# A change to a kernel

A Trainium2 kernel in raw Bass. Each change is traced through the code before it is run; then its result is given, and at the end why.

## The inputs

From the reference program:

~~~python
kernel_name = 'mk_recurrent_d1_jaxref_r8_135a6a'
_drawn_inputs = setup_inputs
def setup_inputs(seed: int=0):
    np.random.seed(seed)
    _w = jnp.asarray
    def _L0_attn_setup():
        import jax, jax.numpy as jnp
        import numpy as np
        NH = 16
        key = jax.random.key(seed)
        ks = jax.random.split(key, 5)
        B, T, D = (2, 256, 256)
        scale = 0.02
        return {'x': jax.random.normal(ks[0], (B, T, D), dtype=jnp.float32), 'Wq': jax.random.normal(ks[1], (D, D), dtype=jnp.float32) * scale, 'Wk': jax.random.normal(ks[2], (D, D), dtype=jnp.float32) * scale, 'Wv': jax.random.normal(ks[3], (D, D), dtype=jnp.float32) * scale, 'Wo': jax.random.normal(ks[4], (D, D), dtype=jnp.float32) * scale}
    _L0_attn_in = _L0_attn_setup()
    def _L0_ffn_setup():
        import jax, jax.numpy as jnp
        import numpy as np
        DIM = 256
        HID = 704
        ZERO_POINT = 128.0
        def _qlinear(x, wq, scale):
            W = (wq.astype(jnp.float32) - ZERO_POINT) * scale[:, None]
            return jnp.einsum('bsd,hd->bsh', x, W)
        key = jax.random.key(seed)
        ks = jax.random.split(key, 7)
        B, S = (4, 256)
        sg = jax.random.uniform(ks[1], (HID,)) * (0.02 / np.sqrt(DIM)) + 0.0001
        su = jax.random.uniform(ks[3], (HID,)) * (0.02 / np.sqrt(DIM)) + 0.0001
        sd = jax.random.uniform(ks[5], (DIM,)) * (0.02 / np.sqrt(HID)) + 0.0001
        return {'x': jax.random.normal(ks[0], (B, S, DIM), dtype=jnp.float32), 'wq_gate': jax.random.randint(ks[2], (HID, DIM), 0, 32, dtype=jnp.int32), 's_gate': sg, 'wq_up': jax.random.randint(ks[4], (HID, DIM), 0, 32, dtype=jnp.int32), 's_up': su, 'wq_down': jax.random.randint(ks[6], (DIM, HID), 0, 32, dtype=jnp.int32), 's_down': sd}
    _L0_ffn_in = _L0_ffn_setup()
    _d = {'L0_attn_x': _L0_attn_in['x'], 'L0_attn_Wq': _L0_attn_in['Wq'], 'L0_attn_Wk': _L0_attn_in['Wk'], 'L0_attn_Wv': _L0_attn_in['Wv'], 'L0_attn_Wo': _L0_attn_in['Wo'], 'L0_ffn_wq_gate': _L0_ffn_in['wq_gate'], 'L0_ffn_s_gate': _L0_ffn_in['s_gate'], 'L0_ffn_wq_up': _L0_ffn_in['wq_up'], 'L0_ffn_s_up': _L0_ffn_in['s_up'], 'L0_ffn_wq_down': _L0_ffn_in['wq_down'], 'L0_ffn_s_down': _L0_ffn_in['s_down']}
    _x0 = _d['L0_attn_x']
    _d['L0_attn_x'] = jax.random.normal(jax.random.fold_in(jax.random.key(seed), 1), (4, 512, 256), dtype=_x0.dtype)
    del _x0
    return _d
def setup_inputs(seed=0):
    import zlib
    import numpy as np
    out = dict(_drawn_inputs(seed))
    spreads = {}
    factors = {'L0_attn_Wq': 8.0,
     'L0_attn_Wk': 8.0,
     'L0_attn_Wv': 8.0,
     'L0_attn_Wo': 8.0,
     'L0_ffn_s_gate': 8.0,
     'L0_ffn_s_up': 8.0,
     'L0_ffn_s_down': 8.0}
    for name, (base, spread) in spreads.items():
        noise = np.random.default_rng([zlib.crc32(name.encode()), seed]).standard_normal(out[name].shape)
        drawn = base * np.exp(spread * noise) if base else spread * noise
        out[name] = jnp.asarray(drawn.astype(out[name].dtype))
    for name, factor in factors.items():
        out[name] = (out[name] * factor).astype(out[name].dtype)
    return out
~~~

## The kernel

This version passes the check below. Parts that the changes do not touch are left out, as marked.

~~~python
from contextlib import ExitStack
import concourse.bass as bass
from concourse import mybir
ALU = mybir.AluOpType
ACT = mybir.ActivationFunctionType
F32 = mybir.dt.float32
F32R = mybir.dt.float32r
BF16 = mybir.dt.bfloat16
I32 = mybir.dt.int32
P = 128
B, T, D = 4, 512, 256
NH, HD = 16, 16
HID = 704
KD = D // P
TT = T // P
HT = -(-HID // P)
HIDP = HT * P
GH = 4
NG = NH // GH
HH = NH // 2
# ... lines 21 to 26 stand in the diff
SCALE = float(HD) ** -0.5
NEG = -1e38
LOWEST = -3e38
MAGIC = float(0x5F3759DF)
NEWTON = 4
LN_STEPS = 2 * TT + 3 + 3 * NEWTON
SM0, SM1, ST0, ST1, BZ, GA, GB, MI = range(8)
# ... lines 34 to 39 stand in the diff
    return ring[(SLOTS * g + k) % 4] if g < 2 else ring[k % 3]
def slot_blocks(k):
    if k < GH:
        return [(k, 0, 0)]
# ... lines 44 to 46 left out
SLOT_OF = {(a, j): (k, c) for k in range(SLOTS) for a, j, c in slot_blocks(k)}
def max_blocks(k):
    return [(a, TT - 1 - j, c) for a, j, c in slot_blocks(k)]
def build(nc, x, wqkvT, woT, wgT, wuT, wdT, sg, su, sd, out):
    with ExitStack() as ctx:
        def sb(name, shape, dt=F32):
            return ctx.enter_context(nc.sbuf_tensor(name, shape, dt))
        def sem(name):
            return ctx.enter_context(nc.semaphore(name))
        ps = ctx.enter_context(nc.psum_tensor("ps", [P, 8, 512], F32))
        qp = sb("qp", [P, NH, T], F32R)
        kp = sb("kp", [P, NH, T], F32R)
# ... lines 59 to 65 left out
        woh = sb("woh", [P, KD, D], F32R)
# ... lines 67 to 71 left out
        hh = sb("hh", [P, HT, T], F32R)
# ... lines 73 to 76 left out
        zc = zbuf[:, 1, :]
        lc = zbuf[:, 2, :]
        rl = sb("rl", [P, RC])
        zh = sb("zh", [P, 2, T], F32R)
# ... lines 81 to 92 left out
        nw = sb("nw", [P, 4, TT])
        nwi = sb("nwi", [P, 2, TT], I32)
        sgt = sb("sgt", [P, 3, HT])
        hsg = sb("hsg", [P, HT])
        qk_dram = nc.dram_tensor("qk_scratch", [2, 2, HH, 2, HD, T], F32, kind="Internal").ap()
        z_dram = nc.dram_tensor("z_scratch", [NG, P, T], F32, kind="Internal").ap()
        rl_dram = nc.dram_tensor("rl_scratch", [2, HH, T], F32, kind="Internal").ap()
        zero_dram = nc.dram_tensor("zero_scratch", [2, HH, T], F32, kind="Internal").ap()
        x_loaded = sem("x_loaded")
        wqkv_loaded, wo_loaded, gu_loaded, wd_loaded = map(
            sem, ("wqkv_loaded", "wo_loaded", "gu_loaded", "wd_loaded"))
        sc_loaded, sd_loaded, zero_stored = map(sem, ("sc_loaded", "sd_loaded", "zero_stored"))
        qk_stored = [sem(f"qk_stored_{c}") for c in range(4)]
        pack_loaded = [sem("pack_loaded_a"), sem("pack_loaded_b")]
        c_loaded = sem("c_loaded")
        z_stored = sem("z_stored")
        l_loaded = [sem("l_loaded_a"), sem("l_loaded_b")]
        rl_stored = sem("rl_stored")
        z_loaded = [sem("z_loaded_a"), sem("z_loaded_b")]
        res_loaded, out_stored = sem("res_loaded"), sem("out_stored")
        consts, pool_step, gu_float, wd_float = map(sem, ("consts", "pool_step", "gu_float", "wd_float"))
        qp_zero, kp_zero, kp_ones, dve_const = map(sem, ("qp_zero", "kp_zero", "kp_ones", "dve_const"))
        hi_done, lo_done, sc_step = map(sem, ("hi_done", "lo_done", "sc_step"))
        ln_step, xn_done, xt_ready, xhi_done, xlo_done = map(
            sem, ("ln_step", "xn_done", "xt_ready", "xhi_done", "xlo_done"))
        qk_ready, qhi_done, qlo_done, v_ready, v_done = map(
            sem, ("qk_ready", "qhi_done", "qlo_done", "v_ready", "v_done"))
        gu_ready, tanh_done, gate_done, h_done, hhi_done, hlo_done = map(
            sem, ("gu_ready", "tanh_done", "gate_done", "h_done", "hhi_done", "hlo_done"))
        f_ready, f_done, fth_done, u_done = map(sem, ("f_ready", "f_done", "fth_done", "u_done"))
        sm_ready, max_done, cn_done, ct_ready, ct_copied = map(
            sem, ("sm_ready", "max_done", "cn_done", "ct_ready", "ct_copied"))
        st_ready, exp_done, mask_done, pv_done, z_copied = map(
            sem, ("st_ready", "exp_done", "mask_done", "pv_done", "z_copied"))
        rl_done, zn_done, zhi_done, o_ready, o_used, out_done = map(
            sem, ("rl_done", "zn_done", "zhi_done", "o_ready", "o_used", "out_done"))
        zlo_done = [sem("zlo_done_a"), sem("zlo_done_b")]
        stage = [act[:], xn[:].rearrange("p i d -> p (i d)").rearrange("p (s n) -> p s n", s=2)] * 2
        flat = pt[:].rearrange("p s n -> p (s n)")
        n_qkv, n_o, n_gu = KD * 3 * D, KD * D, 2 * KD * HIDP
        raw_qkv = flat[:, 0:n_qkv]
        raw_o = flat[:, n_qkv:n_qkv + n_o]
        raw_gu = flat[:, n_qkv + n_o:n_qkv + n_o + n_gu]
        raw_d = zbuf[:].rearrange("p a n -> p (a n)")
        def first(b):
            return isinstance(b, int) and b == 0
        def last(b):
            return isinstance(b, int) and b == B - 1
        def carry(engine, register):
            engine.reg_alu(register, register, 1, ALU.bitwise_or)
        block = ctx.enter_context(nc.Block())
        @block.sync
        def _(sp):
            sp.dma_start(xin[:], x[0].rearrange("(i p) d -> p i d", p=P)).then_inc(x_loaded, 16)
            sp.dma_start(raw_qkv.rearrange("p (k n) -> p k n", k=KD),
                         wqkvT.rearrange("(k p) n -> p k n", p=P)).then_inc(wqkv_loaded, 16)
            g4 = raw_gu.bitcast(I32).rearrange("p (w k n) -> p w k n", w=2, k=KD)
            sp.dma_start(g4[:, 0], wgT.rearrange("(k p) n -> p k n", p=P)).then_inc(gu_loaded, 16)
            sp.dma_start(g4[:, 1], wuT.rearrange("(k p) n -> p k n", p=P)).then_inc(gu_loaded, 16)
            sp.dma_start(raw_o.rearrange("p (k n) -> p k n", k=KD),
                         woT.rearrange("(k p) n -> p k n", p=P)).then_inc(wo_loaded, 16)
# ... lines 154 to 168 stand in the diff
                sp.wait_ge(z_stored, 16 * (NG * b + g + 1))
            def load_z(b, g):
                half, part = g // 2, 64 * (g % 2)
                if g == 0 and not first(b):
# ... lines 173 to 176 left out
                sp.dma_start(zbuf[part:part + 64, 1, :], rows[:, 0:HD, :]).then_inc(z_loaded[half], 16)
            def load_sums(b, half):
                if half == 1:
                    sp.wait_ge(rl_stored, 16 * (2 * b + 1))
                elif not first(b):
                    sp.wait_ge(rl_stored, 32 * b)
                sums = z_dram[2 * half:2 * half + 2].rearrange("g (a r) (d c) -> (g a) r d c", a=GH, c=RC)
                sp.dma_start(rl[:], sums[:, HD, :, :]).then_inc(l_loaded[half], 16)
            def rl_trip(b, half):
                sp.wait_ge(rl_done, 2 * b + half + 1)
                sp.dma_start(rl_dram[half], rl[:]).then_inc(rl_stored, 16)
                sp.wait_ge(rl_stored, 16 * (2 * b + half + 1))
                sp.dma_start(lc, rl_dram[half].rearrange("h (o n) -> h o n", o=1).to_broadcast([HH, HD, T])
                             ).then_inc(z_loaded[half], 16)
            def c_rows(b, g):
                sp.wait_ge(ct_copied, NG * b + g + 1)
                sp.dma_start(qp[ROWC:ROWC + 2, GH * g:GH * (g + 1), :].bitcast(F32),
                             ctr[:].bitcast(F32)).then_inc(c_loaded, 16)
            def store_out(b, p):
                sp.wait_ge(out_done, 2 * b + p + 1)
                sp.dma_start(out[b].rearrange("(i p) d -> p i d", p=P)[:, 2 * p:2 * p + 2, :],
# ... lines 198 to 213 stand in the diff
                    load_sums(b - 1, 1)
                stack(b, 1)
                if not first(b):
                    load_z(b - 1, 2)
# ... lines 218 to 220 left out
                if first(b):
                    sp.wait_ge(xn_done, TT)
# ... lines 223 to 226 left out
                sp.dma_start(xin[:], x[B - 1 if last(b) else b + 1].rearrange("(i p) d -> p i d", p=P)
# ... lines 228 to 230 left out
                store_z(b, 0)
                load_z(b, 0)
                c_rows(b, 3)
                store_z(b, 1)
                load_z(b, 1)
                load_sums(b, 0)
                if not last(b):
# ... lines 238 to 246 stand in the diff
                batch(b)
            batch(B - 1)
            store_z(B - 1, 3)
            load_sums(B - 1, 1)
            load_z(B - 1, 2)
            load_z(B - 1, 3)
            rl_trip(B - 1, 1)
            store_out(B - 1, 0)
            store_out(B - 1, 1)
            sp.wait_ge(out_stored, 32 * B)
        @block.tensor
        def _(pe):
# ... lines 259 to 262 left out
            def transpose_x(b):
                pe.wait_ge(xn_done, TT * (b + 1))
                if not first(b):
                    pe.wait_ge(max_done, NG * SLOTS * b)
                for k in range(KD):
                    for i in range(TT):
                        last = nc.tensor.transpose(ps[:, SM0 + k, i * P:(i + 1) * P],
                                                   xn[:, i, k * P:(k + 1) * P], ident[:])
                    last.then_inc(xt_ready, 1)
            def project_qk(b, c):
                if c == 0:
                    pe.wait_ge(xlo_done, KD * (b + 1))
                    if first(b):
                        pe.wait_ge(hi_done, 1)
                        pe.wait_ge(lo_done, 1)
                if c == 2:
                    pe.wait_ge(qlo_done, 4 * b + 1)
                col = (c % 2) * D + (c // 2) * P
                for k in range(KD):
                    mm = split3(ps[:, QK_BANKS[c], :], wh[:, k, col:col + P], wl[:, k, col:col + P],
                                xh[:, k, :], xl[:, k, :], k == 0, k == KD - 1)
                mm.then_inc(qk_ready, 1)
            def project_v(b):
                for n in range(2):
                    for i in (2 * n, 2 * n + 1):
                        for k in range(KD):
                            rows = slice(i * P, (i + 1) * P)
                            dst = ps[:, ST0 + n, (i % 2) * D:(i % 2 + 1) * D]
                            last = split3(dst, xh[:, k, rows], xl[:, k, rows], wh[:, k, 2 * D:], wl[:, k, 2 * D:],
                                          k == 0, k == KD - 1)
                    last.then_inc(v_ready, 1)
            def gate_up(b, m, between=None):
                banks = (GA, GB) if m % 2 == 0 else (MI, BZ)
                if m == 0 and first(b):
                    pe.wait_ge(hi_done, 4)
# ... lines 298 to 300 left out
                if m == 1 and not first(b):
                    pe.wait_ge(f_done, TT * b)
                if m >= 2:
                    pe.wait_ge(h_done, HT * b + m - 1)
                cols = slice(m * P, (m + 1) * P)
                for w in range(2):
                    if w == 1 and m == 0 and not first(b):
                        pe.wait_ge(exp_done, NG * SLOTS * b)
                    if w == 1 and m == 1 and not first(b):
                        pe.wait_ge(z_copied, NG * b)
                    if w == 1 and m == HT - 1:
                        pe.wait_ge(ct_copied, NG * b + 1)
                    for k in range(KD):
                        last = split3(ps[:, banks[w], :], guh[:, w, k, cols], gul[:, w, k, cols],
                                      xh[:, k, :], xl[:, k, :], k == 0, k == KD - 1)
                        if between and (w, k) != (1, 1):
                            between(2 * w + k)
                last.then_inc(gu_ready, 1)
                if between:
                    between(3)
# ... lines 321 to 328 stand in the diff
                if g == 0 and k == 2:
                    pe.wait_ge(v_done, 2 * b + 2)
                if g == 1 and k in (6, 7) and not first(b):
                    pe.wait_ge(o_used, 2 * (b - 1) + k - 5)
                if g == 2 and k == 2:
                    pe.wait_ge(h_done, HT * b + 5)
                depth = len(MAX_RING[g // 2])
                if g < 2 and n >= depth:
                    pe.wait_ge(max_done, NG * SLOTS * b + n - depth + 1)
                if g >= 2 and (g, k) != (2, 2):
                    before = {0: (g - 1, 6 if g == 2 else 9), 1: (g - 1, 7 if g == 2 else 7), 2: (g - 1, 8)}
                    pg, pk = before[k] if k < depth else (g, k - depth)
                    pe.wait_ge(max_done, NG * SLOTS * b + SLOTS * pg + pk + 1)
                for a, i, c in max_blocks(k):
                    h, w = GH * g + a, (i + 1) * P
                    last = nc.tensor.matmul(ps[:, max_bank(g, k), c:c + w], qp[:, h, i * P:(i + 1) * P],
                                            kp[:, h, 0:w], start=True, stop=True)
                last.then_inc(sm_ready, 1)
            def transpose_c(b, g):
                pe.wait_ge(cn_done, 2 * (NG * b + g + 1))
                if g < 2:
                    pe.wait_ge(h_done, HT * b + (4 if g == 0 else HT))
                else:
                    pe.wait_ge(f_done, TT * b + g - 1)
                dst = ps[:, BZ, 0:P] if g == 0 else ps[:, MI, 0:P]
                nc.tensor.transpose(dst, cn[:], ident[:]).then_inc(ct_ready, 1)
            def project_out(b, over_maxima=True):
                for half in range(2):
                    pe.wait_ge(zlo_done[half], b + 1)
                if over_maxima:
                    pe.wait_ge(max_done, NG * SLOTS * (b + 1) + 14)
                for n in range(2):
                    for i in (2 * n, 2 * n + 1):
                        rows = slice(i * P, (i + 1) * P)
                        for k in range(2):
                            dst = ps[:, SM0 + n, (i % 2) * D:(i % 2 + 1) * D]
                            last = split3(dst, zh[:, k, rows], zl[:, k, rows], woh[:, k, :], wol[:, k, :],
                                          k == 0, k == 1)
                    last.then_inc(o_ready, 1)
            def scores_slot(b, g, k):
# ... lines 369 to 371 left out
                if n == 0:
                    pe.wait_ge(h_done, HT * b + 5)
                elif n < 3:
                    pe.wait_ge(max_done, NG * SLOTS * b + 2 * SLOTS - 2 + n)
                else:
                    pe.wait_ge(exp_done, NG * SLOTS * b + n - 2)
                blocks = slot_blocks(k)
                for a, j, c in blocks:
                    h = GH * g + a
                    last = nc.tensor.matmul(ps[:, ST_RING[n % 3], c:c + T - j * P], kp[:, h, j * P:(j + 1) * P],
                                            qp[:, h, j * P:], start=True, stop=True)
                last.then_inc(st_ready, 1)
            def values(b, g, js, stage):
                if js[0] == 0 and g == 0:
                    pe.wait_ge(h_done, HT * (b + 1))
                elif js[0] == 0:
                    pe.wait_ge(z_copied, NG * b + g)
                pe.wait_ge(mask_done, SLOTS * (NG * b + g) + (4, 8, 10)[stage])
                for j in js:
                    for a in range(GH):
                        k, c = SLOT_OF[a, j]
                        last = nc.tensor.matmul(ps[32 * a:32 * a + HD + 1, BZ, j * P:],
                                                vt[:, j, GH * g + a, :], pt[:, k, c:c + T - j * P],
                                                start=(j == 0), stop=(j == 2))
                last.then_inc(pv_done, 1)
            def project_down(b, i, ms):
                if ms[0] == 0 and i == 0:
                    pe.wait_ge(hlo_done, HT * (b + 1))
                    if first(b):
                        pe.wait_ge(hi_done, 5)
                        pe.wait_ge(lo_done, 5)
                elif ms[0] == 0:
                    pe.wait_ge(f_done, TT * b + i)
                if ms[0] == 0 and i + 1 < NG:
                    pe.wait_ge(ct_copied, NG * b + i + 2)
                rows = slice(i * P, (i + 1) * P)
                for m in ms:
                    mm = split3(ps[:, MI, 0:D], hh[:, m, rows], hl[:, m, rows], wdh[:, m, :], wdl[:, m, :],
                                m == 0, m == HT - 1)
                if ms[-1] == HT - 1:
                    mm.then_inc(f_ready, 1)
            def batch(b):
# ... lines 414 to 418 left out
                gate_up(b, 0, None if first(b) else last_values)
                project_v(b)
                for m in range(1, HT):
                    gate_up(b, m, lambda q: maxima_slot(b, *TILE_SLOTS[m][q]))
                    if m == HT - 2:
                        if not first(b):
                            project_out(b - 1)
                        transpose_c(b, 0)
                for g in range(NG):
                    for k in range(SLOTS):
                        scores_slot(b, g, k)
                        if g + 2 < NG:
                            maxima_slot(b, g + 2, k)
                        if g and k == 1:
# ... lines 433 to 444 stand in the diff
            pe.wait_ge(consts, 2)
            transpose_x(0)
            for c in range(4):
                project_qk(0, c)
            batch(0)
            with pe.Fori(1, B - 1) as b:
                batch(b)
            batch(B - 1)
            values(B - 1, 3, (1, 3), 1)
            values(B - 1, 3, (2,), 2)
            project_out(B - 1, over_maxima=False)
        @block.scalar
# ... lines 457 to 464 stand in the diff
                    nc.scalar.copy(guh[:, w].rearrange("p k n -> p (k n)"),
                                   raw_gu[:, w * KD * HIDP:(w + 1) * KD * HIDP]).then_inc(hi_done, 1)
            def split_x(b):
                for k in range(KD):
                    act_e.wait_ge(xt_ready, KD * b + k + 1)
                    if k == 0 and not first(b):
                        act_e.wait_ge(v_ready, 2 * b)
                        act_e.wait_ge(gu_ready, HT * b)
                    nc.scalar.copy(xh[:, k, :], ps[:, SM0 + k, :]).then_inc(xhi_done, 1)
            def chunk_hi(b, c):
                act_e.wait_ge(qk_ready, 4 * b + c + 1)
                if c < 2 and not first(b):
                    act_e.wait_ge(pack_loaded[0], 80 * b)
                    act_e.wait_ge(pack_loaded[1], 80 * b)
                if c == 0 and not first(b):
                    act_e.wait_ge(hlo_done, HT * b)
                if c == 1:
                    act_e.wait_ge(xt_ready, KD * (b + 1))
                if c >= 2:
                    act_e.wait_ge(qk_stored[c - 2], 32 * (b + 1))
                nc.scalar.copy(stage[c][:, 0, :].bitcast(F32R), ps[:, QK_BANKS[c], :]).then_inc(qhi_done, 1)
            def store_qk(b, c):
# ... lines 487 to 492 stand in the diff
                if g or not first(b):
                    act_e.wait_ge(c_loaded, 16 * (n - 1))
                src = ps[0:32, BZ, 0:P] if g == 0 else ps[0:32, MI, 0:P]
                nc.scalar.copy(ctr[:], src).then_inc(ct_copied, 1)
            def copy_z(b, g):
                act_e.wait_ge(pv_done, 3 * (NG * b + g + 1))
                if g or not first(b):
                    act_e.wait_ge(z_stored, 16 * (NG * b + g))
                nc.scalar.copy(zs, ps[:, BZ, :]).then_inc(z_copied, 1)
            def ffn_tanh(b, i):
                act_e.wait_ge(f_done, TT * b + i + 1)
                if i or not first(b):
                    act_e.wait_ge(u_done, TT * b + i)
                nc.scalar.activation(fth[:], u[:, i, :], ACT.Tanh, scale=0.5).then_inc(fth_done, 1)
            def batch(b):
                if not first(b):
                    ffn_tanh(b - 1, TT - 1)
                    copy_z(b - 1, NG - 1)
                for m in range(HT):
                    if m == 1:
                        for n in range(2):
                            act_e.wait_ge(v_ready, 2 * b + n + 1)
                            nc.scalar.copy(vt[:, 2 * n:2 * n + 2, :, 0:HD],
                                           ps[:, ST0 + n, :].rearrange("p (i h d) -> p i h d", i=2, d=HD)
                                           ).then_inc(v_done, 1)
                    if m == HT - 1:
                        copy_c(b, 0)
                    act_e.wait_ge(gu_ready, HT * b + m + 1)
                    if m >= 2:
                        act_e.wait_ge(hlo_done, HT * b + m - 1)
                    if m == 0:
                        act_e.wait_ge(qk_stored[2], 32 * (b + 1))
                    if m == 0 and first(b):
                        act_e.wait_ge(sc_step, 1)
# ... lines 527 to 532 stand in the diff
                    act_e.wait_ge(lo_done, 5)
                for g in range(NG):
                    for k in range(SLOTS):
                        act_e.wait_ge(st_ready, SLOTS * (NG * b + g) + k + 1)
                        if k in (0, 4, 8) and not (first(b) and g == 0):
                            act_e.wait_ge(pv_done, 3 * (NG * b + g) - 2 + k // 4)
                        nc.scalar.activation(pt[:, k, :], ps[:, ST_RING[(SLOTS * g + k) % 3], :], ACT.Exp,
# ... lines 540 to 546 left out
                        if g == 3 and not last(b):
                            if k == 0:
                                split_x(b + 1)
                            if k in (3, 5, 7, 9):
                                chunk_hi(b + 1, (k - 3) // 2)
                            if k in (5, 7, 9):
                                store_qk(b + 1, (k - 5) // 2)
# ... lines 554 to 559 stand in the diff
                chunk_hi(0, c)
                if c:
                    store_qk(0, c - 1)
            store_qk(0, 3)
            batch(0)
            with act_e.Fori(1, B - 1) as b:
                batch(b)
# ... lines 567 to 572 stand in the diff
            pool.reg_mov(spare, 1)
            nc.gpsimd.memset(ident[:], 0.0).then_inc(pool_step, 1)
            nc.gpsimd.memset(tri[:], 0.0).then_inc(pool_step, 1)
            pool.wait_ge(pool_step, 2)
            nc.gpsimd.affine_select(out=ident[:], in_=ident[:], compare_op=ALU.not_equal, fill=1.0, base=0,
                                    pattern=[[-1, P]], channel_multiplier=1).then_inc(consts, 1)
# ... lines 579 to 612 stand in the diff
                if first(b):
                    pool.wait_ge(wd_loaded, 16)
                    nc.gpsimd.tensor_scalar(raw_d, raw_d.bitcast(I32), -ZERO_POINT, 1.0, ALU.add, ALU.mult).then_inc(wd_float, 1)
                for g in range(NG):
                    for k in range(SLOTS):
                        pool.wait_ge(exp_done, SLOTS * (NG * b + g) + k + 1)
# ... lines 619 to 621 left out
                        carry(pool, spare)
# ... lines 623 to 626 left out
            with pool.Fori(1, B - 1) as b:
                batch(b)
            batch(B - 1)
            split_z(B - 1, 0)
            split_z(B - 1, 1)
            pool.wait_ge(consts, spare)
        @block.vector
        def _(dve):
            spare = dve.alloc_register("dve_spare")
            dve.reg_mov(spare, 1)
            nc.vector.memset(u[0:HD, :, :], 1.0).then_inc(dve_const, 1)
            nc.vector.memset(vt[:, :, :, HD:HD + 1], 1.0).then_inc(dve_const, 1)
            nc.vector.memset(cn[:], 0.0).then_inc(dve_const, 1)
            def newton(b):
                s = [LN_STEPS * b]
                def step(ins, wait=True):
                    s[0] = s[0] + 1
                    ins.then_inc(ln_step, 1)
                    if wait:
                        dve.wait_ge(ln_step, s[0])
                dve.wait_ge(x_loaded, 16 * (b + 1))
                if not first(b):
                    dve.wait_ge(qk_stored[3], 32 * b)
                for i in range(TT):
                    step(nc.vector.bn_stats(stats[:, i, :], xin[:, i, :]), i == TT - 1)
                carry(dve, spare)
                for i in range(TT):
                    step(nc.vector.bn_aggr(mv[:, i, :], stats[:, i, :]), i == TT - 1)
                v, y, t = nw[:, 0, :], nw[:, 1, :], nw[:, 2, :]
                step(nc.vector.tensor_scalar(v, mv[:, :, 1], EPS, None, ALU.add))
                step(nc.vector.tensor_scalar(nwi[:, 0, :], v.bitcast(I32), 1, None, ALU.logical_shift_right))
                step(nc.vector.tensor_scalar(y.bitcast(I32), nwi[:, 0, :], -1.0, MAGIC, ALU.mult, ALU.add))
                for _ in range(NEWTON):
                    step(nc.vector.tensor_tensor(t, y, y, ALU.mult))
                    step(nc.vector.scalar_tensor_tensor(t, t, -0.5, v, ALU.mult, ALU.mult))
                    step(nc.vector.scalar_tensor_tensor(y, t, 1.5, y, ALU.add, ALU.mult))
                for i in range(TT):
                    nc.vector.tensor_scalar(xn[:, i, :], xin[:, i, :], mv[:, i, 0:1], nw[:, 1, i:i + 1],
                                            ALU.subtract, ALU.mult).then_inc(xn_done, 1)
# ... lines 666 to 672 left out
            def invert_sums(b, half):
                if half or not first(b):
                    dve.wait_ge(zn_done, 2 * b + half)
                dve.wait_ge(l_loaded[half], 16 * (b + 1))
                nc.vector.reciprocal(rl[:], rl[:]).then_inc(rl_done, 1)
            def norm_z(b, half):
                dve.wait_ge(z_loaded[half], 48 * (b + 1))
                nc.vector.tensor_tensor(zc, zc, lc, ALU.mult).then_inc(zn_done, 1)
            def hidden(b, m):
                gbank, ubank = (GA, GB) if m % 2 == 0 else (MI, BZ)
                a = act[:, m % 2, :]
                n = HT * b + m + 1
                dve.wait_ge(tanh_done, n)
                nc.vector.scalar_tensor_tensor(a, a, 1.0, ps[:, gbank, :], ALU.add, ALU.mult).then_inc(gate_done, 1)
                dve.wait_ge(gate_done, n)
                nc.vector.scalar_tensor_tensor(a, ps[:, ubank, :], sgt[:, 2, m:m + 1], a,
                                               ALU.mult, ALU.mult).then_inc(h_done, 1)
            def maxima(b, g, k):
                dve.wait_ge(sm_ready, SLOTS * (NG * b + g) + k + 1)
# ... lines 692 to 694 left out
                for a, i, c in max_blocks(k):
# ... lines 696 to 698 left out
                    last = nc.vector.tensor_tensor_reduce(s, s, tri[:, T - w:], 1.0, LOWEST, ALU.add, ALU.max,
                                                          mx[:, n:n + 1])
                last.then_inc(max_done, 1)
            def negate(b, g):
                n = NG * b + g + 1
                dve.wait_ge(max_done, SLOTS * n)
                if g or not first(b):
                    dve.wait_ge(ct_ready, n - 1)
                nc.vector.tensor_scalar(cn[:, 0:UNITS].bitcast(F32R), mx[:], -1.0, None, ALU.mult).then_inc(cn_done, 1)
                dve.wait_ge(cn_done, 2 * n - 1)
                nc.vector.scalar_tensor_tensor(cn[:, UNITS:2 * UNITS], mx[:], -1.0, cn[:, 0:UNITS],
                                               ALU.mult, ALU.subtract).then_inc(cn_done, 1)
            def finish(b):
                for n in range(2):
                    k = 2 * b + n + 1
                    dve.wait_ge(o_ready, k)
                    un = u[:, 2 * n:2 * n + 2, :]
                    nc.vector.scalar_tensor_tensor(un, ps[:, SM0 + n, :].rearrange("p (i d) -> p i d", i=2), 0.5, un,
                                                   ALU.mult, ALU.mult).then_inc(o_used, 1)
                    dve.wait_ge(o_used, k)
                    yield_wait(b, n)
                    nc.vector.tensor_tensor(xin[:, 2 * n:2 * n + 2, :], xin[:, 2 * n:2 * n + 2, :], un,
                                            ALU.add).then_inc(out_done, 1)
            def yield_wait(b, n):
                if n == 0:
                    if isinstance(b, int) and b == B - 1:
                        dve.wait_ge(x_loaded, 16 * (B + 1))
                    else:
                        dve.wait_ge(res_loaded, 16 * (b + 1))
            def scale_f(b, i):
                dve.wait_ge(f_ready, TT * b + i + 1)
# ... lines 730 to 736 stand in the diff
            def gate_f(b, i):
                dve.wait_ge(fth_done, TT * b + i + 1)
                nc.vector.scalar_tensor_tensor(u[:, i, :], fth[:], 1.0, u[:, i, :],
                                               ALU.add, ALU.mult).then_inc(u_done, 1)
            def split_x(b):
                for k in range(KD):
                    dve.wait_ge(xhi_done, KD * b + k + 1)
                    nc.vector.tensor_tensor(xl[:, k, :], ps[:, SM0 + k, :], xh[:, k, :].bitcast(F32),
                                            ALU.subtract).then_inc(xlo_done, 1)
            def chunk_lo(b, c):
                dve.wait_ge(qhi_done, 4 * b + c + 1)
                nc.vector.tensor_tensor(stage[c][:, 1, :].bitcast(F32R), ps[:, QK_BANKS[c], :], stage[c][:, 0, :],
                                        ALU.subtract).then_inc(qlo_done, 1)
            def batch(b):
# ... lines 751 to 772 stand in the diff
                                            wdh[:].rearrange("p m n -> p (m n)").bitcast(F32),
                                            ALU.subtract).then_inc(lo_done, 1)
                for g in range(NG):
                    for k in range(SLOTS):
# ... lines 777 to 781 left out
                            gate_f(b, g - 1)
                    if g + 2 < NG:
                        negate(b, g + 2)
                    if g == 2 and not last(b):
# ... lines 786 to 807 stand in the diff
                chunk_lo(0, c)
            dve.wait_ge(sc_loaded, 32)
            nc.vector.tensor_scalar(hsg[:], sgt[:, 0, :], 0.5, None, ALU.mult).then_inc(sc_step, 1)
            dve.wait_ge(sc_step, 1)
            nc.vector.tensor_tensor(sgt[:, 2, :], hsg[:], sgt[:, 1, :], ALU.mult).then_inc(sc_step, 1)
            dve.wait_ge(sc_step, 2)
            dve.wait_ge(dve_const, 3)
            batch(0)
            with dve.Fori(1, B - 1) as b:
                batch(b)
            dve.wait_ge(consts, spare)
            batch(B - 1)
            scale_f(B - 1, TT - 1)
            gate_f(B - 1, TT - 1)
            norm_z(B - 1, 0)
            invert_sums(B - 1, 1)
            norm_z(B - 1, 1)
# ... lines 825 to 849 left out
~~~

## The check

Each version is built for the chip and then run in the instruction-level simulator with its race detector on. The run must end, and the outputs must be finite and agree with the reference within bounds. A version can fail by a data race, a semaphore race, a deadlock, NaN or inf, wrong values, a read of memory that it has not written, or a refusal by the build. The simulator fills memory that was never written with NaN and refuses most reads of bytes that still belong to an earlier tile.

## Change 1, to the kernel above

~~~diff
--- before.py
+++ after.py
@@ -21,6 +21,7 @@
 UNITS = GH * TT
 SLOTS = 10
 RC = T // HD
+Z_TILES = (0, 3)
 ROWC = 3 * HD
 EPS = 1e-5
 ZERO_POINT = 128.0
@@ -34,6 +35,7 @@
 MAX_RING = ((SM0, SM1, ST0, ST1), (SM0, SM1, GA))
 ST_RING = (GB, ST0, ST1)
 QK_BANKS = (GA, SM0, GA, SM1)
+QK_SLOTS = (2, 4, 6, 8)
 TILE_SLOTS = {m: [divmod(4 * (m - 1) + q, SLOTS) for q in range(4)] for m in range(1, HT)}
 def max_bank(g, k):
     ring = MAX_RING[g // 2]
@@ -154,15 +156,17 @@
             sp.dma_start(sgt[:, 0, :], sg).then_inc(sc_loaded, 16)
             sp.dma_start(sgt[:, 1, :], su).then_inc(sc_loaded, 16)
             sp.dma_start(sdb[:], sd.rearrange("(a d) -> a d", a=1).to_broadcast([P, D])).then_inc(sd_loaded, 16)
+            sp.dma_start(raw_d.bitcast(I32).rearrange("p (m n) -> p m n", m=HT),
+                         wdT.rearrange("(m p) n -> p m n", p=P)).then_inc(wd_loaded, 16)
             sp.wait_ge(qp_zero, 1)
             sp.dma_start(zero_dram, qp[64:66, 0:HH, :].bitcast(F32)).then_inc(zero_stored, 16)
-            sp.wait_ge(kp_zero, 1)
             sp.wait_ge(dve_const, 1)
-            sp.dma_start(kp[ROWC:ROWC + 2, :, :].bitcast(F32), u[0:HD, :, :]).then_inc(kp_ones, 16)
-            sp.dma_start(raw_d.bitcast(I32).rearrange("p (m n) -> p m n", m=HT),
-                         wdT.rearrange("(m p) n -> p m n", p=P)).then_inc(wd_loaded, 16)
             sp.wait_ge(zero_stored, 16)
-            sp.wait_ge(kp_ones, 16)
+            def k_ones(half):
+                sp.wait_ge(qp_zero, half + 1)
+                sp.wait_ge(kp_zero, half + 1)
+                sp.dma_start(kp[ROWC:ROWC + 2, HH * half:HH * (half + 1), :].bitcast(F32),
+                             u[0:HH, :, :]).then_inc(kp_ones, 16)
             def store_z(b, g):
                 sp.wait_ge(z_copied, NG * b + g + 1)
                 sp.dma_start(z_dram[g], zs).then_inc(z_stored, 16)
@@ -198,16 +202,18 @@
                              xin[:, 2 * p:2 * p + 2, :]).then_inc(out_stored, 16)
             def stack(b, half):
                 heads = slice(HH * half, HH * (half + 1))
+                if first(b):
+                    k_ones(half)
                 if not first(b):
                     sp.wait_ge(st_ready, NG * SLOTS * b - (0 if half else 2 * SLOTS))
-                for c in (2 * half, 2 * half + 1):
-                    sp.wait_ge(qk_stored[c], 32 * (b + 1))
                 for w, buf, both, again in ((0, qp, 0, 2 * HD), (1, kp, HD, 0)):
+                    sp.wait_ge(qk_stored[2 * half + w], 32 * (b + 1))
                     sp.dma_start(buf[both:both + 2 * HD, heads, :].bitcast(F32),
                                  qk_dram[w, half].rearrange("h s d n -> (s d) h n")).then_inc(pack_loaded[half], 16)
                     sp.dma_start(buf[again:again + HD, heads, :].bitcast(F32),
                                  qk_dram[w, half, :, 0].rearrange("h d n -> d h n")).then_inc(pack_loaded[half], 16)
-                sp.dma_start(qp[ROWC:ROWC + 2, heads, :].bitcast(F32), zero_dram).then_inc(pack_loaded[half], 16)
+                    if w == 0:
+                        sp.dma_start(qp[ROWC:ROWC + 2, heads, :].bitcast(F32), zero_dram).then_inc(pack_loaded[half], 16)
             def batch(b):
                 if not first(b):
                     store_z(b - 1, 3)
@@ -238,9 +244,9 @@
                     sp.wait_ge(xn_done, TT * (b + 2))
                     sp.dma_start(xin[:], x[b].rearrange("(i p) d -> p i d", p=P)).then_inc(res_loaded, 16)
                 rl_trip(b, 0)
-                store_z(b, 2)
                 if not last(b):
                     stack(b + 1, 0)
+                store_z(b, 2)
             stack(0, 0)
             batch(0)
             with sp.Fori(1, B - 1) as b:
@@ -321,8 +327,8 @@
             def maxima_slot(b, g, k):
                 if k == 0 and g % 2 == 0:
                     pe.wait_ge(pack_loaded[g // 2], 16 * 5 * (b + 1))
-                if k == 0 and first(b) and g == 0:
-                    pe.wait_ge(kp_ones, 16)
+                if k == 0 and first(b) and g % 2 == 0:
+                    pe.wait_ge(kp_ones, 16 * (g // 2 + 1))
                 n = SLOTS * g + k
                 if g == 0 and k == 1:
                     pe.wait_ge(qlo_done, 4 * b + 4)
@@ -433,12 +439,14 @@
                             values(b, g - 1, (1, 3), 1)
                         if k == 2 and g + 1 < NG:
                             transpose_c(b, g + 1)
-                        if k >= 4:
+                        if g < 3 and k >= 4:
                             project_down(b, g, (k - 4,))
+                        if g == 3 and k < 3:
+                            project_down(b, g, (2 * k, 2 * k + 1))
                         if g and k == 4:
                             values(b, g - 1, (2,), 2)
-                        if not last(b) and g == 3 and k in (2, 4, 6, 8):
-                            project_qk(b + 1, k // 2 - 1)
+                        if not last(b) and g == 3 and k in QK_SLOTS:
+                            project_qk(b + 1, QK_SLOTS.index(k))
                     values(b, g, (0,), 0)
                     if g == 2 and not last(b):
                         transpose_x(b + 1)
@@ -457,8 +465,6 @@
         def _(act_e):
             act_e.wait_ge(wqkv_loaded, 16)
             nc.scalar.copy(wh[:].rearrange("p k n -> p (k n)"), raw_qkv).then_inc(hi_done, 1)
-            act_e.wait_ge(wo_loaded, 16)
-            nc.scalar.copy(woh[:].rearrange("p k n -> p (k n)"), raw_o).then_inc(hi_done, 1)
             def split_gu_hi():
                 for w in range(2):
                     act_e.wait_ge(gu_float, w + 1)
@@ -487,6 +493,16 @@
                 act_e.wait_ge(qlo_done, 4 * b + c + 1)
                 for s in range(2):
                     act_e.dma_start(qk_dram[c % 2, c // 2, :, s], stage[c][:, s, :]).then_inc(qk_stored[c], 16)
+            def hidden_hi(b, m):
+                act_e.wait_ge(h_done, HT * b + m + 1)
+                if m == 0 and not first(b):
+                    act_e.wait_ge(f_ready, TT * b)
+                nc.scalar.copy(hh[:, m, :], act[:, m % 2, :]).then_inc(hhi_done, 1)
+            def z_hi(b, half):
+                act_e.wait_ge(zn_done, 2 * b + half + 1)
+                if half == 0 and not first(b):
+                    act_e.wait_ge(o_ready, 2 * b)
+                nc.scalar.copy(zh[:, half, :], zc).then_inc(zhi_done, 1)
             def copy_c(b, g):
                 n = NG * b + g + 1
                 act_e.wait_ge(ct_ready, n)
@@ -527,6 +543,9 @@
                     gbank = GA if m % 2 == 0 else MI
                     nc.scalar.activation(act[:, m % 2, :], ps[:, gbank, :], ACT.Tanh,
                                          scale=hsg[:, m:m + 1]).then_inc(tanh_done, 1)
+                    if m in Z_TILES and not first(b):
+                        z_hi(b - 1, Z_TILES.index(m))
+                    hidden_hi(b, m)
                 if first(b):
                     act_e.wait_ge(wd_float, 1)
                     nc.scalar.copy(wdh[:].rearrange("p m n -> p (m n)"), raw_d).then_inc(hi_done, 1)
@@ -554,6 +573,8 @@
                 if not last(b):
                     store_qk(b + 1, 3)
             split_x(0)
+            act_e.wait_ge(wo_loaded, 16)
+            nc.scalar.copy(woh[:].rearrange("p k n -> p (k n)"), raw_o).then_inc(hi_done, 1)
             for c in range(4):
                 if c == 2:
                     split_gu_hi()
@@ -567,6 +588,8 @@
             batch(B - 1)
             ffn_tanh(B - 1, TT - 1)
             copy_z(B - 1, NG - 1)
+            z_hi(B - 1, 0)
+            z_hi(B - 1, 1)
         @block.gpsimd
         def _(pool):
             spare = pool.alloc_register("pool_spare")
@@ -579,34 +602,28 @@
             nc.gpsimd.affine_select(out=tri[:, T - P:], in_=tri[:, T - P:], compare_op=ALU.is_ge, fill=NEG,
                                     base=0, pattern=[[-1, P]], channel_multiplier=1).then_inc(consts, 1)
             pool.wait_ge(consts, 2)
-            nc.gpsimd.memset(qp[:].bitcast(F32), 0.0).then_inc(qp_zero, 1)
-            nc.gpsimd.memset(kp[:].bitcast(F32), 0.0).then_inc(kp_zero, 1)
-            for w in range(2):
-                pool.wait_ge(gu_loaded, 32)
-                part = raw_gu[:, w * KD * HIDP:(w + 1) * KD * HIDP]
-                nc.gpsimd.tensor_scalar(part, part.bitcast(I32), -ZERO_POINT, 1.0, ALU.add, ALU.mult).then_inc(gu_float, 1)
-            pool.wait_ge(qp_zero, 1)
-            pool.wait_ge(kp_zero, 1)
+            for half in range(2):
+                heads = slice(HH * half, HH * (half + 1))
+                nc.gpsimd.memset(qp[:, heads, :].bitcast(F32), 0.0).then_inc(qp_zero, 1)
+                nc.gpsimd.memset(kp[:, heads, :].bitcast(F32), 0.0).then_inc(kp_zero, 1)
+                if half == 0:
+                    for w in range(2):
+                        pool.wait_ge(gu_loaded, 32)
+                        part = raw_gu[:, w * KD * HIDP:(w + 1) * KD * HIDP]
+                        nc.gpsimd.tensor_scalar(part, part.bitcast(I32), -ZERO_POINT, 1.0,
+                                                ALU.add, ALU.mult).then_inc(gu_float, 1)
+            pool.wait_ge(qp_zero, 2)
+            pool.wait_ge(kp_zero, 2)
             pool.wait_ge(gu_float, 2)
             def split_z(b, half):
                 n = 2 * b + half
-                pool.wait_ge(zn_done, n + 1)
-                if half == 0 and not first(b):
-                    pool.wait_ge(o_ready, 2 * b)
-                carry(pool, spare)
-                nc.gpsimd.tensor_scalar(zh[:, half, :], zc, 1.0, 1.0, ALU.mult, ALU.mult).then_inc(zhi_done, 1)
                 pool.wait_ge(zhi_done, n + 1)
                 nc.gpsimd.tensor_tensor(zl[:, half, :], zc, zh[:, half, :].bitcast(F32),
                                         ALU.subtract).then_inc(zlo_done[half], 1)
             def batch(b):
                 for m in range(HT):
-                    if m in (0, 4) and not first(b):
-                        split_z(b - 1, m // 4)
-                    pool.wait_ge(h_done, HT * b + m + 1)
-                    if m == 0 and not first(b):
-                        pool.wait_ge(f_ready, TT * b)
-                    carry(pool, spare)
-                    nc.gpsimd.tensor_scalar(hh[:, m, :], act[:, m % 2, :], 1.0, 1.0, ALU.mult, ALU.mult).then_inc(hhi_done, 1)
+                    if m in Z_TILES and not first(b):
+                        split_z(b - 1, Z_TILES.index(m))
                     pool.wait_ge(hhi_done, HT * b + m + 1)
                     nc.gpsimd.tensor_tensor(hl[:, m, :], act[:, m % 2, :], hh[:, m, :].bitcast(F32),
                                             ALU.subtract).then_inc(hlo_done, 1)
@@ -730,7 +747,7 @@
                 if i == 0:
                     if first(b):
                         dve.wait_ge(sd_loaded, 16)
-                        dve.wait_ge(kp_ones, 16)
+                        dve.wait_ge(kp_ones, 32)
                     else:
                         dve.wait_ge(out_done, 2 * b)
                 nc.vector.tensor_tensor(u[:, i, :], ps[:, MI, 0:D], sdb[:], ALU.mult).then_inc(f_done, 1)
@@ -751,22 +768,18 @@
                 if not first(b):
                     scale_f(b - 1, TT - 1)
                     gate_f(b - 1, TT - 1)
-                    norm_z(b - 1, 0)
-                hidden(b, 0)
-                for m in range(1, HT):
-                    for g, k in TILE_SLOTS[m]:
+                for m in range(HT):
+                    for g, k in TILE_SLOTS.get(m, ()):
                         maxima(b, g, k)
-                        if (g, k) == (0, SLOTS - 1):
-                            negate(b, 0)
+                        if k == SLOTS - 1:
+                            negate(b, g)
+                    if m in Z_TILES and not first(b):
+                        norm_z(b - 1, Z_TILES.index(m))
                     hidden(b, m)
-                    if not first(b):
-                        if m == 1:
-                            invert_sums(b - 1, 1)
-                        if m == 3:
-                            norm_z(b - 1, 1)
-                        if m == 4:
-                            finish(b - 1)
-                negate(b, 1)
+                    if m == 1 and not first(b):
+                        invert_sums(b - 1, 1)
+                    if m == 4 and not first(b):
+                        finish(b - 1)
                 if first(b):
                     dve.wait_ge(hi_done, 5)
                     nc.vector.tensor_tensor(wdl[:].rearrange("p m n -> p (m n)"), raw_d,
@@ -786,22 +799,20 @@
                         newton(b + 1)
                 if not last(b):
                     split_x(b + 1)
-                    chunk_lo(b + 1, 0)
-                    chunk_lo(b + 1, 1)
-                    chunk_lo(b + 1, 2)
                 invert_sums(b, 0)
                 if not last(b):
-                    chunk_lo(b + 1, 3)
+                    for c in range(4):
+                        chunk_lo(b + 1, c)
+            newton(0)
             dve.wait_ge(hi_done, 1)
             nc.vector.tensor_tensor(wl[:].rearrange("p k n -> p (k n)"), raw_qkv,
                                     wh[:].rearrange("p k n -> p (k n)").bitcast(F32),
                                     ALU.subtract).then_inc(lo_done, 1)
+            split_x(0)
             dve.wait_ge(hi_done, 2)
             nc.vector.tensor_tensor(wol[:].rearrange("p k n -> p (k n)"), raw_o,
                                     woh[:].rearrange("p k n -> p (k n)").bitcast(F32),
                                     ALU.subtract).then_inc(lo_done, 1)
-            newton(0)
-            split_x(0)
             for c in range(4):
                 if c == 2:
                     split_gu_lo()
~~~

### Trace

1. The hunks, in order.
- Constants: `Z_TILES = (0, 3)` and `QK_SLOTS` are added.
- SP prologue: the `wd_loaded` DMA into `raw_d` (zbuf) moves earlier. The single ones DMA, with its `sp.wait_ge(kp_ones, 16)`, becomes `k_ones(half)`.
- `stack`: it calls `k_ones` when first, waits on `qk_stored` per `w`, and loads the zero rows after `w == 0`.
- SP batch: `store_z(b, 2)` follows `stack(b + 1, 0)`.
- PE: `kp_ones` is waited at 16 for g=0 and 32 for g=2. `project_down` for g=3 runs at k=0..2 in pairs (bank MI).
- ACT: the `woh` copy moves after `split_x(0)`; `hidden_hi` and `z_hi` take over `hh` and `zh`.
- Pool: memsets are halved, and `split_z` keeps only the `zl` part.
- DVE: `kp_ones` is waited at 32; `norm_z`, `negate`, `invert_sums`, `chunk_lo` and `newton(0)` are reordered.

2. `wd_loaded` earlier: does anything else hold zbuf? Its other users are `zs`, `zc`, `lc` and the z loads of batch 0. `load_z(0, 0)` needs `z_copied`, which follows the exps, and ACT issues those after `act_e.wait_ge(lo_done, 5)`, so `raw_d` has been consumed. The size is HT*D = 6*256 = 1536 = 3*512. Closed.

3. Shapes and zeroing in `k_ones`. `kp[48:50, 8 heads, 512]` is 2*8*512 = 8192 elements; `u[0:8]` is 8*4*256 = 8192. The ones come from the memset of `u[0:HD]`, awaited by `dve_const` 1. Pool increments `qp_zero` and `kp_zero` once per half, and `k_ones(half)` waits for `half + 1` on both, so the pack loads also follow the zeroing. `zero_dram` reads `qp[64:66, 0:HH]`, which is half 0 only, after `qp_zero` 1. The ones rows 48..49 of kp are disjoint from the packed rows 0..47. The overwrite of `u` waits for `kp_ones` 32. The data side is sound.

4. The count on `kp_ones`. Now two DMAs, `k_ones(0)` and `k_ones(1)`, each add 16 to one semaphore, and PE waits `pe.wait_ge(kp_ones, 16 * (g // 2 + 1))`, which is 16 at g=0. Can the second DMA be in flight before that wait is met by the first?
SP issues `k_ones(0)`; waits `qk_stored[0]` 32; issues three loads; waits `qk_stored[1]` 32; issues two loads. Then it enters `batch(0)`, where the `not first(b)` work is skipped, and `stack(0, 1)` issues `k_ones(1)` after `qp_zero` 2 and `kp_zero` 2. No wait on `kp_ones` lies between them: the old `sp.wait_ge(kp_ones, 16)` is gone. Does another wait imply that DMA 0 landed? `qk_stored` comes from ACT after `qlo_done`, from DVE and PE projections; none of those waits on `kp_ones`. The pool's memsets do not either. DVE's only wait is 32, later.

5. Could PE hold back `k_ones(1)`? Its wait of 16 comes at maxima slot (0,0), during `gate_up(0, 1)`, after `pack_loaded[0]` reaches 80. `k_ones(1)` needs nothing from that point. So its increments and PE's wait for 16 are concurrent. `pack_loaded[0]` counts other DMAs and says nothing about `k_ones(0)`.
Does one SP queue order the two? The Trainium skill's DMA page, "DMA: Bandwidth & Descriptors", says completion is not FIFO per issuing engine, and that two in-flight DMAs sharing a semaphore can fill each other's count. So eight from each can satisfy the 16 while rows 48..49 of heads 0..7 are still zero. The wait can be met by different increments. This is a finding.

6. Other DMA semaphores for comparison. `gu_loaded` is waited at 32, `sc_loaded` at 32, and `qk_stored[c]` at 32, each the full total in flight. `pack_loaded`, `l_loaded` and `z_loaded` have one semaphore per half. `c_loaded` is serialized by ACT waiting `16 * (n - 1)` before the next copy. Only `kp_ones` now has a partial threshold with two DMAs open.

7. `store_z(b, 2)` after `stack(b + 1, 0)`: a cycle? The stack needs `qk_stored[1]` from ACT's `store_qk(b+1, 1)` at g=3, k=7. ACT's `copy_z(b, 2)` needs only `z_stored` 16*(4b+2), from `store_z(b, 1)`. `copy_z(b, 3)` needs 16*(4b+3), but runs in the next batch, after SP has gone on. No cycle.

8. `project_down(b, 3, ...)` at k=0 waits `f_done` 4b+3, thus `scale_f(b, 2)`. Its place in DVE's loop is left out, but at g=3 DVE has no maxima, and the printed part shows no exp wait. `newton(b+1)` is already behind it, as PE's `transpose_x` needed `xn_done`. Pairs (0,1),(2,3),(4,5) start at m=0, stop at m=5 and increment `f_ready` once. The `transpose_c(b, 3)` use of MI was awaited through `ct_copied` 4b+4 at i=2. This closes as far as printed.

9. `hidden_hi` and `z_hi` on ACT, b=1. For m=0, ACT does tanh 0, then `z_hi(0, 0)` waiting `zn_done` 1, then `hidden_hi` waiting `h_done` 7. DVE does `norm_z(0, 0)`, then `hidden(1, 0)`. Pool does `zl`, then `hl`. The orders agree. For m=3, tanh 3 needs `hlo_done` 8, then `z_hi(0, 1)` needs `zn_done` 2. DVE needs `rl_trip(0, 1)`, fed by `invert_sums(0, 1)` at m=1. Overwrites of `hh` and `hl` follow `f_ready` 4b; those of `zh` and `zl` follow `o_ready`. `act` is reused only after `hlo_done` m-1, which follows `hhi_done`. Sound.

10. `negate(b, 1)` now precedes `hidden(b, 5)` and waits `ct_ready` 4b+1. `transpose_c(b, 0)` needs `h_done` 6b+4, given by m=3, and `project_out(b-1)` needs `max_done` 40b+14 (m=4 reaches 16). `finish` at m=4 frees slots (1,6) and (1,7). No cycle.

11. Prologue order: `newton(0)`, `wl`, `split_x(0)`, `wol` on DVE against wh, `split_x(0)`, `woh` on ACT. `hi_done` and `lo_done` keep their sequence 1, 2. `invert_sums(b, 0)` before `chunk_lo` needs `load_sums(b, 0)`, which SP issues before the stack. The last trip's `z_hi(3, 0)` and `z_hi(3, 1)` match the DVE tail. Closed.

12. Weighing: one fault stands, the PE wait of 16 on `kp_ones` while a second, unordered DMA can raise the same semaphore. The stale-row read would be its consequence, so the semaphore race is expected to be reported first. Doubt remains over how strictly the checker treats two DMAs of one queue. The forecast is a semaphore race.

Verdict before the run: it fails with a semaphore race (chance of passing: 24 in 100).

### Result

The version failed with a semaphore race.

~~~text
SemaphoreRace: PE (I-417) waits for semaphore $129 kp_ones >= 16, which can be met by SP (I-67) (incremented it to 16) and also by SP (I-77) (incremented it to 32): on hardware the wait may pass after either.
~~~

## Trying a fix

Steps 4 and 5 found this fault. SP (I-67) is `k_ones(0)`, which brings `kp_ones` to 16, and SP (I-77) is `k_ones(1)`, which brings it to 32; PE (I-417) waits for 16. A repair must order the second DMA after the first one's increments; a guarded SP wait inside `k_ones` does.

~~~diff
--- before.py
+++ after.py
@@ -166,4 +166,6 @@
                 sp.wait_ge(qp_zero, half + 1)
                 sp.wait_ge(kp_zero, half + 1)
+                if half:
+                    sp.wait_ge(kp_ones, 16 * half)
                 sp.dma_start(kp[ROWC:ROWC + 2, HH * half:HH * (half + 1), :].bitcast(F32),
                              u[0:HH, :, :]).then_inc(kp_ones, 16)
~~~

At half 1 SP waits until `kp_ones` is 16, when only `k_ones(0)` can have raised it. The increments to 32 then follow those that PE counted, so PE's wait for 16 has one meaning, and DVE's 32 is the full total. No cycle arises, since `k_ones(0)` depends on nothing later in SP's stream. The remaining risk is a second fault hidden among the reordered DVE and ACT work, partly in left-out lines. Chance of passing: 77 in 100.

The patched version passed the check.

The pass confirms that the added SP wait removes the race and that no second fault showed; the patched version was not run on a chip. The wait gives up any overlap of the two ones DMAs, and holds the loads of `stack(0, 1)` until the first has completed. The sentence before the patch that a repair "must order the second DMA after the first one's increments" is too strict: a semaphore for each half, with every wait on `kp_ones` changed to match, would also separate the counts.

## Why change 1 failed

A wait for at least a count is safe against an increment that it does not count when that increment is ordered after the wait or after the counted increments. The message applies this rule, and the Trainium skill's DMA page, "DMA: Bandwidth & Descriptors", agrees: completion is not FIFO per issuing engine, and two DMAs in flight on one semaphore can fill each other's count. Before the change there was one ones DMA, so 16 was its full count.

No chip was run. By that page the 32-row pack loads, issued later on SP with k 16 as printed, put their ordered increments on the SDMA engines of `k_ones(0)` too, so `pack_loaded[0]` at 80 follows its data, and the race may do no harm there. If the rows were late all the same, maxima values would survive, since the matching qp rows are then zero. A score using rows still zero after the c rows arrive would lose its subtracted maximum.

The trace in hindsight. The forecast of the trace was right. Steps 4 and 5 decided it.

Step 5's "eight from each" is false by the DMA page: with destination dim 2 and source dim 8, as printed, k is 2, so each DMA posts 14 at once and the pair shows 28 before any data need land.

Step 5's statement that `pack_loaded[0]` "says nothing about `k_ones(0)`" is also false by that page, whose ordered increments land after every earlier write of the same SDMA engine; it does not change the count on `kp_ones`.

Step 7's "needs only `z_stored` 16*(4b+2)" is false: `copy_z(b, 2)` also waits `pv_done` 3*(4b+3).

Step 12's doubt about two DMAs of one queue is settled for this case: the checker does not order the increments that these two make on `kp_ones`. Step 8 rests on left-out DVE lines, and step 7 on the left-out place where `copy_z(b, 2)` is called. The patched version passed with those orders unchanged.

To carry over. When one DMA is split into two that keep one semaphore, check whether any wait asks for less than the total of all DMAs that can be in flight. If so, order the uncounted increments after that wait or after the increments that it counts, for instance by an issuer wait between the DMAs, or give each DMA its own semaphore.
